# Software-pipelining the final phase: layer-norm, residual, transpose and sampling work interleaved across batches on the Scalar, Vector and Tensor engines

A Trainium2 kernel in raw Bass, reviewed for correctness before it was run.

## The reference

~~~python
import numpy as np
import jax
import jax.numpy as jnp
def _softmax(x, axis=-1):
    return jax.nn.softmax(x, axis=axis)
def _gelu(x):
    return jax.nn.gelu(x, approximate=True)
def _silu(x):
    return jax.nn.silu(x)
def _sigmoid(x):
    return jax.nn.sigmoid(x)
def _layernorm(x, axis=-1, eps=1e-05):
    m = jnp.mean(x, axis=axis, keepdims=True)
    v = jnp.var(x, axis=axis, keepdims=True)
    return (x - m) / jnp.sqrt(v + eps)
def _scatter_add(tgt, idx, src, axis=0):
    return tgt.at[idx].add(src)
def _segment_sum(src, seg, n):
    return jax.ops.segment_sum(src, seg, n)
kernel_name = 'mk_cond_resid_d4_seqx_r4_7ab9fc'
def setup_inputs(seed: int=0):
    np.random.seed(seed)
    _w = jnp.asarray
    def _rec_inputs():
        import jax
        import jax.numpy as jnp
        _rk = jax.random.key(seed)
        x = -1.394e-06 + 0.9999 * jax.random.normal(jax.random.fold_in(_rk, 1), (4, 512, 512), jnp.float32)
        _lenS = 512 - jax.random.randint(jax.random.fold_in(_rk, 7), (4,), 0, max(1, 512 // 4) + 1, jnp.int32)
        _lenS2 = 512 - jax.random.randint(jax.random.fold_in(_rk, 8), (4,), 0, max(1, 512 // 4) + 1, jnp.int32)
        cond_2048 = -0.00499425 + 1.0058 * jax.random.normal(jax.random.fold_in(_rk, 11), (4, 512), jnp.float32)
        return (x, cond_2048)
    x, cond_2048 = _rec_inputs()
    def _L0_cond_setup():
        import jax, jax.numpy as jnp
        import numpy as np
        B, T, D = (16, 128, 512)
        key = jax.random.key(seed)
        k0, k1, k2, k3 = jax.random.split(key, 4)
        scale = 1.0 / np.sqrt(D)
        return {'initial_state': jax.random.normal(k0, (B, D), jnp.float32), 'inputs': jax.random.normal(k1, (B, T, D), jnp.float32), 'W_ih': jax.random.normal(k2, (D, 3 * D), jnp.float32) * scale, 'W_hh': jax.random.normal(k3, (D, 3 * D), jnp.float32) * scale, 'b_ih': jnp.zeros((3 * D,), jnp.float32), 'b_hh': jnp.zeros((3 * D,), jnp.float32)}
    _L0_cond_all = _L0_cond_setup()
    _L0_cond_in = {k: v for k, v in _L0_cond_all.items() if k in ('W_ih', 'W_hh', 'b_ih', 'b_hh')}
    del _L0_cond_all
    def _L1_cond_setup():
        import jax, jax.numpy as jnp
        import numpy as np
        DT = 0.01
        EPSILON = 0.08
        ALPHA = 0.7
        BETA = 0.8
        CLAMP = 20.0
        B, T, N = (64, 128, 512)
        def _derivative(q, p, drive, coupling, bias):
            i_couple = jnp.tanh(q) @ coupling.T
            dq = q - q ** 3 / 3.0 - p + drive + i_couple + bias
            dp = EPSILON * (q + ALPHA - BETA * p)
            return (dq, dp)
        def _rk4_step(q, p, drive, coupling, bias):
            dq1, dp1 = _derivative(q, p, drive, coupling, bias)
            dq2, dp2 = _derivative(q + 0.5 * DT * dq1, p + 0.5 * DT * dp1, drive, coupling, bias)
            dq3, dp3 = _derivative(q + 0.5 * DT * dq2, p + 0.5 * DT * dp2, drive, coupling, bias)
            dq4, dp4 = _derivative(q + DT * dq3, p + DT * dp3, drive, coupling, bias)
            q_next = q + DT / 6.0 * (dq1 + 2 * dq2 + 2 * dq3 + dq4)
            p_next = p + DT / 6.0 * (dp1 + 2 * dp2 + 2 * dp3 + dp4)
            q_next = jnp.clip(q_next, -CLAMP, CLAMP)
            p_next = jnp.clip(p_next, -CLAMP, CLAMP)
            return (q_next, p_next)
        key = jax.random.key(seed)
        k1, k2, k3, k4 = jax.random.split(key, 4)
        return {'q0': jax.random.normal(k1, (B, N), dtype=jnp.float32), 'p0': jax.random.normal(k2, (B, N), dtype=jnp.float32), 'input_drive_seq': jax.random.normal(k3, (B, T, N), dtype=jnp.float32), 'coupling': jax.random.normal(k4, (N, N), dtype=jnp.float32) * 0.01, 'bias': jnp.zeros((N,), dtype=jnp.float32)}
    _L1_cond_all = _L1_cond_setup()
    _L1_cond_in = {k: v for k, v in _L1_cond_all.items() if k in ('coupling', 'bias')}
    del _L1_cond_all
    def _L2_cond_setup():
        import jax, jax.numpy as jnp
        import numpy as np
        NUM_BLOCKS = 8
        NUM_LAYERS = 4
        EPS = 1e-06
        key = jax.random.key(seed)
        ks = jax.random.split(key, 6)
        B, S, H = (4, 1024, 512)
        inputs = jax.random.normal(ks[0], (B, S, H), dtype=jnp.float32)
        query_vectors = jax.random.normal(ks[1], (NUM_LAYERS, H), dtype=jnp.float32) * 0.01
        lim = float(np.sqrt(6.0 / (H + H)))
        Wk = jax.random.uniform(ks[2], (H, H), minval=-lim, maxval=lim, dtype=jnp.float32)
        Wo = jax.random.uniform(ks[3], (H, H), minval=-lim, maxval=lim, dtype=jnp.float32)
        rms_weight = jnp.ones((H,), dtype=jnp.float32)
        ln_gamma = jnp.ones((H,), dtype=jnp.float32)
        ln_beta = jnp.zeros((H,), dtype=jnp.float32)
        return {'inputs': inputs, 'layer_idx': 1, 'rms_weight': rms_weight, 'query_vectors': query_vectors, 'Wk': Wk, 'Wo': Wo, 'ln_gamma': ln_gamma, 'ln_beta': ln_beta}
    _L2_cond_all = _L2_cond_setup()
    _L2_cond_in = {k: v for k, v in _L2_cond_all.items() if k in ('rms_weight', 'Wk', 'Wo', 'ln_gamma', 'ln_beta')}
    del _L2_cond_all
    def _L3_cond_setup():
        import jax, jax.numpy as jnp
        import numpy as np
        N, C, L_IN, L_OUT = (32, 64, 512, 512)
        key = jax.random.key(seed)
        k1, k2 = jax.random.split(key)
        inp = jax.random.normal(k1, (N, C, L_IN), dtype=jnp.float32)
        grid = jax.random.uniform(k2, (N, L_OUT), dtype=jnp.float32) * 2.0 - 1.0
        return {'input': inp, 'grid': grid, 'padding_mode': 1, 'align_corners': 1}
    _L3_cond_all = _L3_cond_setup()
    _L3_cond_in = {k: v for k, v in _L3_cond_all.items() if k in ()}
    del _L3_cond_all
    return {'x': x, 'cond_2048': cond_2048, 'L0_cond_W_ih': _L0_cond_in['W_ih'], 'L0_cond_W_hh': _L0_cond_in['W_hh'], 'L0_cond_b_ih': _L0_cond_in['b_ih'], 'L0_cond_b_hh': _L0_cond_in['b_hh'], 'L1_cond_coupling': _L1_cond_in['coupling'], 'L1_cond_bias': _L1_cond_in['bias'], 'L2_cond_rms_weight': _L2_cond_in['rms_weight'], 'L2_cond_Wk': _L2_cond_in['Wk'], 'L2_cond_Wo': _L2_cond_in['Wo'], 'L2_cond_ln_gamma': _L2_cond_in['ln_gamma'], 'L2_cond_ln_beta': _L2_cond_in['ln_beta']}
def reference(x, cond_2048, L0_cond_W_ih, L0_cond_W_hh, L0_cond_b_ih, L0_cond_b_hh, L1_cond_coupling, L1_cond_bias, L2_cond_rms_weight, L2_cond_Wk, L2_cond_Wo, L2_cond_ln_gamma, L2_cond_ln_beta):
    import jax
    import jax.numpy as jnp
    def _L0_cond_ref(initial_state, inputs, W_ih, W_hh, b_ih, b_hh):
        import jax, jax.numpy as jnp
        import numpy as np
        B, T, D = (16, 128, 512)
        def cell(h, x):
            gi = x @ W_ih + b_ih
            gh = h @ W_hh + b_hh
            i_r, i_z, i_n = jnp.split(gi, 3, axis=-1)
            h_r, h_z, h_n = jnp.split(gh, 3, axis=-1)
            r = jax.nn.sigmoid(i_r + h_r)
            z = jax.nn.sigmoid(i_z + h_z)
            n = jnp.tanh(i_n + r * h_n)
            h_new = (1.0 - z) * n + z * h
            return (h_new, h_new)
        xs = jnp.swapaxes(inputs, 0, 1)
        _, hs = jax.lax.scan(cell, initial_state, xs)
        return jnp.swapaxes(hs, 0, 1)
    def _L1_cond_ref(q0, p0, input_drive_seq, coupling, bias):
        import jax, jax.numpy as jnp
        import numpy as np
        DT = 0.01
        EPSILON = 0.08
        ALPHA = 0.7
        BETA = 0.8
        CLAMP = 20.0
        B, T, N = (64, 128, 512)
        def _derivative(q, p, drive, coupling, bias):
            i_couple = jnp.tanh(q) @ coupling.T
            dq = q - q ** 3 / 3.0 - p + drive + i_couple + bias
            dp = EPSILON * (q + ALPHA - BETA * p)
            return (dq, dp)
        def _rk4_step(q, p, drive, coupling, bias):
            dq1, dp1 = _derivative(q, p, drive, coupling, bias)
            dq2, dp2 = _derivative(q + 0.5 * DT * dq1, p + 0.5 * DT * dp1, drive, coupling, bias)
            dq3, dp3 = _derivative(q + 0.5 * DT * dq2, p + 0.5 * DT * dp2, drive, coupling, bias)
            dq4, dp4 = _derivative(q + DT * dq3, p + DT * dp3, drive, coupling, bias)
            q_next = q + DT / 6.0 * (dq1 + 2 * dq2 + 2 * dq3 + dq4)
            p_next = p + DT / 6.0 * (dp1 + 2 * dp2 + 2 * dp3 + dp4)
            q_next = jnp.clip(q_next, -CLAMP, CLAMP)
            p_next = jnp.clip(p_next, -CLAMP, CLAMP)
            return (q_next, p_next)
        drive_tbn = jnp.swapaxes(input_drive_seq, 0, 1)
        def scan_fn(carry, drive):
            q, p = carry
            q, p = _rk4_step(q, p, drive, coupling, bias)
            return ((q, p), q)
        (_, _), q_trace_tbn = jax.lax.scan(scan_fn, (q0, p0), drive_tbn)
        return jnp.swapaxes(q_trace_tbn, 0, 1)
    def _L2_cond_ref(inputs, layer_idx, rms_weight, query_vectors, Wk, Wo, ln_gamma, ln_beta):
        import jax, jax.numpy as jnp
        import numpy as np
        NUM_BLOCKS = 8
        NUM_LAYERS = 4
        EPS = 1e-06
        B, S, H = inputs.shape
        block_size = max(1, S // NUM_BLOCKS)
        n_blocks = S // block_size
        block_repr = inputs.reshape(B, n_blocks, block_size, H).sum(axis=2)
        keys = jnp.einsum('bnh,kh->bnk', block_repr, Wk)
        rms = jnp.sqrt(jnp.mean(keys * keys, axis=-1, keepdims=True) + EPS)
        keys = keys / rms * rms_weight
        q = query_vectors[layer_idx]
        scores = jnp.einsum('bnh,h->bn', keys, q)
        attn = jax.nn.softmax(scores, axis=-1)
        attended = jnp.einsum('bn,bnh->bh', attn, block_repr)
        attended = jnp.broadcast_to(attended[:, None, :], (B, S, H))
        proj = jnp.einsum('bsh,kh->bsk', attended, Wo)
        x = inputs + proj
        mu = jnp.mean(x, axis=-1, keepdims=True)
        var = jnp.mean((x - mu) ** 2, axis=-1, keepdims=True)
        out = (x - mu) / jnp.sqrt(var + EPS) * ln_gamma + ln_beta
        return out
    def _L3_cond_ref(input, grid, padding_mode, align_corners):
        import jax, jax.numpy as jnp
        import numpy as np
        N, C, L_IN, L_OUT = (32, 64, 512, 512)
        L = input.shape[2]
        if align_corners:
            ix = (grid + 1.0) * 0.5 * (L - 1)
        else:
            ix = ((grid + 1.0) * L - 1.0) * 0.5
        x0 = jnp.floor(ix)
        w1 = ix - x0
        w0 = 1.0 - w1
        i0 = x0.astype(jnp.int32)
        i1 = i0 + 1
        i0c = jnp.clip(i0, 0, L - 1)
        i1c = jnp.clip(i1, 0, L - 1)
        v0 = jnp.take_along_axis(input, i0c[:, None, :], axis=2)
        v1 = jnp.take_along_axis(input, i1c[:, None, :], axis=2)
        if padding_mode:
            return w0[:, None, :] * v0 + w1[:, None, :] * v1
        else:
            m0 = ((i0 >= 0) & (i0 < L)).astype(input.dtype)
            m1 = ((i1 >= 0) & (i1 < L)).astype(input.dtype)
            return (w0 * m0)[:, None, :] * v0 + (w1 * m1)[:, None, :] * v1
    x = x + _L0_cond_ref(cond_2048, x, L0_cond_W_ih, L0_cond_W_hh, L0_cond_b_ih, L0_cond_b_hh)
    x = x + _L1_cond_ref(cond_2048, cond_2048, x, L1_cond_coupling, L1_cond_bias)
    x = x + _L2_cond_ref(x, 1, L2_cond_rms_weight, cond_2048, L2_cond_Wk, L2_cond_Wo, L2_cond_ln_gamma, L2_cond_ln_beta)
    x = x + _L3_cond_ref(x, cond_2048, 1, 1)
    return x
_drawn_inputs = setup_inputs
def setup_inputs(seed=0):
    import zlib
    import numpy as np
    out = dict(_drawn_inputs(seed))
    spreads = {'L0_cond_b_ih': (0.0, 0.1),
     'L0_cond_b_hh': (0.0, 0.1),
     'L1_cond_bias': (0.0, 0.1),
     'L2_cond_rms_weight': (1.0, 0.2),
     'L2_cond_ln_gamma': (1.0, 0.2),
     'L2_cond_ln_beta': (0.0, 0.1)}
    factors = {}
    for name, (base, spread) in spreads.items():
        noise = np.random.default_rng([zlib.crc32(name.encode()), seed]).standard_normal(out[name].shape)
        drawn = base * np.exp(spread * noise) if base else spread * noise
        out[name] = jnp.asarray(drawn.astype(out[name].dtype))
    for name, factor in factors.items():
        out[name] = (out[name] * factor).astype(out[name].dtype)
    return out
~~~

## The kernel before

This version passed the check below.

Parts that the change does not touch are left out, as marked.

~~~python
import math
import concourse.bass as bass
from concourse import mybir
from contextlib import ExitStack
fp32 = mybir.dt.float32
fp16 = mybir.dt.float16
i32 = mybir.dt.int32
ALU = mybir.AluOpType
ACT = mybir.ActivationFunctionType
AX = mybir.AxisListType
B, T, D = 4, 512, 512
P = 128
K = D // P
KB = K * B
G3 = 3 * K
GC = G3 * B
DT, EPS, ALPHA, BETA, CLAMP = 0.01, 0.08, 0.7, 0.8, 20.0
STEP = [DT / 2, DT / 2, DT, DT / 6]
BLOCKS, L2_EPS = 8, 1e-6
BLOCK = T // BLOCKS
def recovery_sums():
    def vec(p=0.0, q1=0.0, q2=0.0, q3=0.0, q4=0.0, one=0.0):
# ... lines 23 to 41 left out
UNROLL = 4
HALVES = 2
HK, HC = K // HALVES, KB // HALVES
GATE_ORDER = list(range(2 * K, 3 * K)) + list(range(0, 2 * K))
GATES_AFTER = [range(0, K), range(K, 2 * K), range(2 * K, G3), range(0)]
# ... lines 47 to 55 left out
def build(nc, x, cond, W_ih, W_hh, b_ih, b_hh, coupling, fhn_bias, rms_w, Wk, Wo, ln_g, ln_b, out):
    ctx = ExitStack()
    with ctx:
        def sb(name, shape, dt=fp32):
            return ctx.enter_context(nc.sbuf_tensor(name, shape, dt))
        def ps(name, shape, dt=fp32):
            return ctx.enter_context(nc.psum_tensor(name, shape, dt))
        def sem(name):
            return ctx.enter_context(nc.semaphore(name))
# ... lines 65 to 72 left out
        NS = KB + 2 * G3 + K
# ... lines 74 to 158 left out
        NB = B * BLOCKS
# ... lines 160 to 221 left out
        normed_ready, scaled_ready, shifted_ready, x3_ready = sem("normed_ready"), sem("scaled_ready"), sem("shifted_ready"), sem("x3_ready")
        x3_turned, x3T_ready, sample_mm, final_ready = sem("x3_turned"), sem("x3T_ready"), sem("sample_mm"), sem("final_ready")
        block = ctx.enter_context(nc.Block())
        @block.sync
        def _(sp):
# ... lines 227 to 244 left out
            for e in range(B * K):
                sp.wait_ge(final_ready, e + 1)
                sp.dma_start(out[e // K, (e % K) * P:(e % K + 1) * P, :], normed[:, e // K % 2, e % K, :]).then_inc(out_sem[e % (2 * K)], 16)
            for place in range(2 * K):
                sp.wait_ge(out_sem[place], 16 * (B // 2))
        @block.gpsimd
        def _(pool):
            pool.memset(ident[:, :], 0.0).then_inc(ident_raw, 1)
            pool.wait_ge(ident_raw, 1)
            pool.affine_select(out=ident[:, :], in_=ident[:, :], compare_op=ALU.not_equal, fill=1.0, base=0,
                               pattern=[[-1, P]], channel_multiplier=1).then_inc(ident_ready, 1)
            sums_of = recovery_sums()
# ... lines 257 to 267 left out
            def next_drive(v, t_next):
                pool.wait_ge(h_ready, v)
                pool.tensor_tensor(x1[:, :], xT_all[:, t_next + 1, :, :].rearrange("p k b -> p (k b)"), h[:, :],
                                   ALU.add).then_inc(x1_ready, 1)
                pool.wait_ge(x1_ready, v)
                pool.tensor_tensor(uscaled[:, :], x1[:, :], scol[:, :], ALU.mult).then_inc(uscaled_ready, 1)
                pool.wait_ge(uscaled_ready, v)
                pool.tensor_tensor(uhat[:, :], uscaled[:, :], bhat[:, :], ALU.add).then_inc(uhat_ready, 1)
                pool.wait_ge(uhat_ready, v)
                pool.tensor_tensor(udrive[:, 0:3, :], konst[:, 0:3, :],
                                   uhat[:, :].unsqueeze(1).broadcast_to([P, 3, KB]), ALU.add).then_inc(udrive_ready, 1)
            def start_sums(v):
                pool.wait_ge(phat_ready, v)
# ... lines 281 to 283 left out
                pool.wait_ge(psum_p_ready, v)
                pool.tensor_tensor(sums0[:, :, :], psum_p[:, :, :], udrive[:, :, :], ALU.add).then_inc(sums0_ready, 1)
            pool.wait_ge(whh_ready, 1)
            pool.wait_ge(cpl_ready, 1)
# ... lines 288 to 290 left out
            def step(at, u):
# ... lines 292 to 298 left out
                pool.wait_ge(term_ready[0], now)
                pool.tensor_tensor(sums[:, :, :], sums0[:, :, :], term[:, :, :], ALU.add).then_inc(sums_ready[0], 1)
                for s, lo in ((1, 1), (2, 2), (3, 2)):
                    pool.wait_ge(qhat_ready[s], now)
# ... lines 303 to 307 left out
                    pool.tensor_tensor(sums[:, lo:4, :], sums[:, lo:4, :], term[:, lo:4, :],
                                       ALU.add).then_inc(sums_ready[s], 1)
                    if s == 1:
                        pool.wait_ge(x2_ready, now)
# ... lines 312 to 325 left out
            for b in range(B):
                for n in range(K):
                    e = b * K + n
                    pool.wait_ge(normed_ready, e + 1)
                    pool.tensor_tensor(x3[:, b % 2, n, :], normed[:, b % 2, n, :], gamma_row, ALU.mult).then_inc(scaled_ready, 1)
                    pool.wait_ge(scaled_ready, e + 1)
                    pool.tensor_tensor(x3[:, b % 2, n, :], x3[:, b % 2, n, :], beta_row, ALU.add).then_inc(shifted_ready, 1)
        @block.scalar
        def _(act):
# ... lines 335 to 340 left out
            for b in range(B):
# ... lines 342 to 345 left out
                for n in range(G3):
                    e = b * G3 + n
                    act.wait_ge(gi_mm, e + 1)
                    act.activation(gi[:, b, n, 0:T], pwork[e % 3][:, :], ACT.Identity,
                                   bias=bias3[:, 2, n:n + 1]).then_inc(gi_done, 1)
            k_gate, k_prod, k_half, k_full, k_sixth = [act.alloc_register(f"act_scale{i}") for i in range(5)]
            for n, r in enumerate((k_gate, k_prod, k_half, k_full, k_sixth)):
                act.reg_load(r, kap[0:1, n:n + 1].bitcast(i32))
            k_h = act.alloc_register("act_scale_h")
            act.reg_load(k_h, scale[0:1, 2:3].bitcast(i32))
            k_stage = [k_half, k_half, k_full, k_sixth]
            def gate_input(v, g, read):
                if read is not None:
                    act.wait_ge(z_sum, read)
                act.activation(gate_base[:, KB:3 * KB].rearrange("p (n b) -> p n b", b=B),
                               gi[:, :, 0:2 * K, g].rearrange("p b n -> p n b"), ACT.Copy,
                               scale=k_prod).then_inc(gibase_ready, 1)
            def sigmoid_r(v):
                act.wait_ge(nr_sum, v)
                act.activation(rz[:, 0:KB], gates[:, KB:2 * KB], ACT.Sigmoid, scale=k_gate).then_inc(r_ready, 1)
            def sigmoid_z(v):
                act.wait_ge(z_sum, v)
                act.activation(rz[:, KB:2 * KB], gates[:, 2 * KB:3 * KB], ACT.Sigmoid, scale=k_gate).then_inc(z_ready, 1)
            def candidate(v):
                act.wait_ge(narg_ready, v)
                act.activation(cand[:, :], narg[:, :], ACT.Tanh).then_inc(cand_ready, 1)
            def h_high(v, made):
                act.wait_ge(h_ready, made)
                act.activation(hpart[:, :, 0, :], h[:, :].rearrange("p (k b) -> p k b", b=B), ACT.Copy,
                               scale=k_h).then_inc(h_hi, 1)
            act.wait_ge(clear_ready, 1)
            act.wait_ge(hn_base_ready, 1)
            for v in (1, 2):
                gate_input(v, v - 1, v - 1 if v > 1 else None)
                sigmoid_r(v)
                candidate(v)
# ... lines 382 to 386 left out
            def step(at, u):
                now, tail, gru = at(u + 1), at(u + 2), at(u + 3)
                gate_input(gru, tail, tail)
                for s in range(4):
                    for a in range(HALVES):
                        act.wait_ge(stage_sum[s][a], now)
                        act.activation(tpart[:, (s + 1) % 2, a * HK:(a + 1) * HK, 0, :], qt[:, a, :].rearrange("p (k b) -> p k b", b=B),
                                       ACT.Tanh, scale=k_stage[s])
                        act.activation(tfull[:, a * HC:(a + 1) * HC], qt[:, a, :], ACT.Tanh,
                                       scale=k_stage[s]).then_inc(tanh_ready[s][a], 1)
                    if s < 3:
                        act.activation(sq[:, s + 1, :].rearrange("p (a c) -> p a c", a=HALVES), qt, ACT.Square,
                                       scale=k_stage[s]).then_inc(sq_ready[s + 1], 1)
                        act.activation(qhat[:, s + 1, :].rearrange("p (a c) -> p a c", a=HALVES), qt, ACT.Copy,
                                       scale=STEP[s]).then_inc(qhat_ready[s + 1], 1)
                    else:
                        act.activation(q1raw[:, :].rearrange("p (a c) -> p a c", a=HALVES), qt, ACT.Copy,
                                       scale=k_stage[s]).then_inc(q1raw_ready, 1)
                        act.activation(sq[:, 0, :].rearrange("p (a c) -> p a c", a=HALVES), qt, ACT.Square,
                                       scale=k_stage[s]).then_inc(sq_ready[0], 1)
                        h_high(at(u + 4), gru)
                    if s == 1:
                        sigmoid_r(gru)
                    if s == 2:
                        candidate(gru)
                        sigmoid_z(gru)
            with act.Fori(0, T - UNROLL + 1, UNROLL) as t:
                at = counts(act, t)
                for u in range(UNROLL):
                    step(at, u)
            for k in range(2 * K):
                act.wait_ge(mats_turned, k + 1)
                act.activation(wkT[:, k, :] if k < K else woT[:, k - K, :], bounce[k % 4], ACT.Copy).then_inc(mats_ready, 1)
            for b in range(B):
                for k in range(K):
                    act.activation(spread[:, b, k, :], grid[:, b, :], ACT.Abs, bias=feature[:, k:k + 1]).then_inc(dist_ready, 1)
            act.wait_ge(keys_mm, 1)
            act.activation(scratch[0:NB, :], pwork[0][0:NB, :], ACT.Square, accum_out=sumsq[:, :]).then_inc(sumsq_ready, 1)
            act.wait_ge(var_ready, 1)
            act.activation(root[0:NB, 0:1], newton[0:NB, 0, 0:1], ACT.Sqrt).then_inc(root_ready, 1)
            act.wait_ge(sexp_in, 1)
            act.activation(srow[:, 2, :, :], srow[:, 1, :, :], ACT.Exp).then_inc(sexp_ready, 1)
            act.wait_ge(proj_mm, 1)
            act.activation(proj4, pwork[2][0:B, :], ACT.Copy).then_inc(proj4_ready, 1)
            for b in range(B):
                act.wait_ge(projb_mm, b + 1)
                act.activation(projb[:, b, :], bounce[b], ACT.Copy).then_inc(projb_ready, 1)
            def rows_out(b):
                for n in range(K):
                    e = b * K + n
                    act.wait_ge(x2_turned, e + 1)
                    if b >= 2:
                        act.wait_ge(x3_ready, e - 2 * K + 1)
                    act.activation(x2s[b % 2][:, n, :], bounce[e % 2], ACT.Copy).then_inc(x2s_ready, 1)
            rows_out(0)
            def deviation(b):
                act.wait_ge(lnvar_ready, b + 1)
                act.activation(root[:, :], newton[:, 0, :], ACT.Sqrt).then_inc(lnroot_ready, 1)
            deviation(0)
            for b in range(B):
                act.wait_ge(rstd_ready, b + 1)
                for n in range(K):
                    e = b * K + n
                    if b >= 2:
                        act.wait_ge(out_sem[e % (2 * K)], 16)
                    act.activation(normed[:, b % 2, n, :], ytile[:, n, :], ACT.Identity, bias=shift[:, b % 2, n:n + 1],
                                   scale=rstd[:, b % 2, n:n + 1]).then_inc(normed_ready, 1)
                if b + 1 < B:
                    rows_out(b + 1)
                    deviation(b + 1)
                for n in range(K):
                    e = b * K + n
                    act.wait_ge(x3_turned, e + 1)
                    if e >= 2:
                        act.wait_ge(sample_mm, e - 1)
                    act.activation(x3T[:, e % 2, :, :].rearrange("p k t -> p (k t)"), bounce[2 + e % 2], ACT.Copy).then_inc(x3T_ready, 1)
        @block.vector
        def _(dve):
            done = [0]
            def link(ins):
                done[0] += 1
                ins.then_inc(setup, 1)
                dve.wait_ge(setup, done[0])
            def turn_x(b):
                for n in range(K):
                    e = b * K + n
                    dve.wait_ge(turned, e + 1)
                    dve.tensor_copy(xT[:, n * P:(n + 1) * P, :, b].rearrange("p t k -> p k t"),
                                    bounce[e % 4].rearrange("p (k t) -> p k t", k=K)).then_inc(xT_ready, 1)
            dve.wait_ge(small_turned, 1)
            link(dve.tensor_copy(condT[:, :, :].rearrange("p k b -> p b k"),
                                 pwork[0][:, 0:KB].rearrange("p (b k) -> p b k", k=K)))
            link(dve.tensor_copy(bias3[:, 0:2, :].rearrange("p a n -> p (a n)"), pwork[0][:, KB:KB + 2 * G3]))
            link(dve.tensor_copy(fbias[:, :], pwork[0][:, KB + 2 * G3:NS]))
            link(dve.tensor_copy(bias3[:, 2, :], bias3[:, 0, :]))
            dve.tensor_tensor(bias3[:, 2, 0:2 * K], bias3[:, 0, 0:2 * K], bias3[:, 1, 0:2 * K],
                              ALU.add).then_inc(consts_ready, 1)
            dve.tensor_reduce(amax[:, 2:3], condT[:, :, :].rearrange("p k b -> p (k b)"), AX.X, ALU.max,
                              apply_absolute_value=True).then_inc(amax_ready, 1)
            turn_x(0)
            dve.wait_ge(in_whh, 16)
            dve.tensor_reduce(amax[:, 0:1], w_row, AX.XY, ALU.max, apply_absolute_value=True).then_inc(amax_ready, 1)
            dve.wait_ge(in_c, 16)
            dve.tensor_reduce(amax[:, 1:2], c_row, AX.XY, ALU.max, apply_absolute_value=True).then_inc(amax_ready, 1)
# ... lines 491 to 493 left out
            link(dve.tensor_scalar(pow2[:, :].bitcast(i32), amaxa[:, :].bitcast(i32), 0x7F800000, None, ALU.bitwise_and))
            link(dve.reciprocal(scale[:, :], pow2[:, :]))
            link(dve.tensor_scalar(scale[:, :], scale[:, :], 2.0 ** 14, None, ALU.mult))
            s_w, s_c, s_h = scale[:, 0:1], scale[:, 1:2], scale[:, 2:3]
            link(dve.tensor_tensor(kap[:, 1:2], s_w, s_h, ALU.mult))
            link(dve.reciprocal(kap[:, 0:1], kap[:, 1:2]))
# ... lines 500 to 525 left out
            for k in range(K):
                dve.wait_ge(cturned, k + 1)
                link(dve.tensor_scalar(cpl[:, 0, k, :], bounce[k], s_c, None, ALU.mult))
                ins = dve.scalar_tensor_tensor(cpl[:, 1, k, :], bounce[k], s_c, cpl[:, 0, k, :],
                                               ALU.mult, ALU.subtract)
            ins.then_inc(cpl_ready, 1)
# ... lines 532 to 544 left out
            def sum_nr(v):
                dve.wait_ge(gibase_ready, v)
                dve.wait_ge(nr_mm, v)
                dve.tensor_reduce(gates[:, 0:2 * KB], gate3[0].rearrange("p s c -> p c s")[:, 0:2 * KB, :],
                                  AX.X, ALU.add).then_inc(nr_sum, 1)
            def sum_z(v):
                dve.wait_ge(z_mm, v)
                dve.tensor_reduce(gates[:, 2 * KB:3 * KB], gate3[1].rearrange("p s c -> p c s")[:, 0:KB, :],
                                  AX.X, ALU.add).then_inc(z_sum, 1)
            def reset(v):
                dve.wait_ge(r_ready, v)
                dve.tensor_tensor(gated[:, :], gates[:, 0:KB], rz[:, 0:KB], ALU.mult).then_inc(gated_ready, 1)
            def argument(v, g):
                dve.wait_ge(gated_ready, v)
                dve.scalar_tensor_tensor(narg[:, :].rearrange("p (k b) -> p k b", b=B),
                                         gated[:, :].rearrange("p (k b) -> p k b", b=B), kap[:, 0:1],
                                         gi[:, :, 2 * K:3 * K, g].rearrange("p b n -> p n b"),
                                         ALU.mult, ALU.add).then_inc(narg_ready, 1)
            def difference(v):
                dve.wait_ge(cand_ready, v)
# ... lines 565 to 569 left out
            def new_h(v, read=None):
                if read is not None:
                    dve.wait_ge(x1_ready, read)
                dve.wait_ge(zdiff_ready, v)
                dve.tensor_tensor(h[:, :], zdiff[:, :], cand[:, :], ALU.add).then_inc(h_ready, 1)
            dve.wait_ge(in_rows, 80)
            for c1, c2, o1, o2 in ((1.0, 0.5, ALU.add, ALU.mult), (D - 1.0, 0.0, ALU.mult, ALU.max), (D - 1.0, None, ALU.min, None)):
                ins = (dve.tensor_scalar(grid, grid, c1, c2, o1, o2) if o2 else dve.tensor_scalar(grid, grid, c1, None, o1))
                link(ins)
            for v in (1, 2):
# ... lines 580 to 586 left out
                weigh(v)
                new_h(v, v - 1 if v > 1 else None)
                dve.wait_ge(h_ready, v)
            dve.tensor_tensor(sq[:, 0, :], q1[:, :], q1[:, :], ALU.mult).then_inc(sq_ready[0], 1)
# ... lines 591 to 599 left out
            def window(at, u, s, first=False):
                now, tail, gru = at(u + 1), at(u + 2), at(u + 3)
                if s == 0:
# ... lines 603 to 606 left out
                    dve.tensor_scalar(sqkept[:, :], sq[:, 0, :], CLAMP * CLAMP, -3.0 * (1 + 1 / STEP[0]),
                                      ALU.min, ALU.add).then_inc(sqkept_ready, 1)
                    if not first:
                        h_low(gru)
# ... lines 611 to 614 left out
                    dve.scalar_tensor_tensor(stage_base, cub[:, :], negc3[:, :], drive0[:, :],
                                             ALU.mult, ALU.add).then_inc(base_ready[0], 1)
                else:
                    dve.wait_ge(qhat_ready[s], now)
                    dve.scalar_tensor_tensor(cub[:, :].rearrange("p (a c) -> p a c", a=HALVES),
                                             sq[:, s, :].rearrange("p (a c) -> p a c", a=HALVES), -3.0, qt,
                                             ALU.add, ALU.mult).then_inc(cub_ready[s], 1)
                    if s == 3:
                        difference(gru)
                    dve.wait_ge(sums_ready[s if s == 3 else s - 1], now)
                    dve.wait_ge(cub_ready[s], now)
                    dve.scalar_tensor_tensor(stage_base, cub[:, :], -STEP[s - 1] / 3, sums[:, s - 1, :],
                                             ALU.mult, ALU.add).then_inc(base_ready[s], 1)
                    if s == 2:
                        sum_nr(gru)
# ... lines 630 to 632 left out
                for a in range(HALVES):
                    dve.wait_ge(stage_mm[s][a], now)
                    dve.tensor_reduce(qt[:, a, :], stage3[a].rearrange("p s c -> p c s")[:, 0:HC, :],
                                      AX.X, ALU.add).then_inc(stage_sum[s][a], 1)
                    if s == 3 and a == 0:
                        dve.tensor_scalar(phat[:, :], sums[:, 3, :], clampc[:, 0:1], clampc[:, 1:2],
                                          ALU.min, ALU.max).then_inc(phat_ready, 1)
                if s == 0:
                    dve.tensor_tensor(xT_all[:, at(u), :, :].rearrange("p k b -> p (k b)"), x1keep[:, :], q1[:, :],
                                      ALU.add).then_inc(x2_ready, 1)
                if s == 2:
                    reset(gru)
# ... lines 645 to 665 left out
            dve.wait_ge(x1keep_ready, T)
            dve.tensor_tensor(xT[:, T - 1, :, :].rearrange("p k b -> p (k b)"), x1keep[:, :], q1[:, :],
                              ALU.add).then_inc(x2_ready, 1)
            dve.wait_ge(x2_ready, T + 1)
            for n in range(BLOCKS):
                dve.tensor_reduce(blk[:, :, :, n], xT[:, n * BLOCK:(n + 1) * BLOCK, :, :].rearrange("p t k b -> p k b t"),
                                  AX.X, ALU.add).then_inc(blk_ready, 1)
            made = [0]
            def then(ins):
                made[0] += 1
                ins.then_inc(l2, 1)
                dve.wait_ge(l2, made[0])
            def rsqrt(rows_n, cols, var_done, root_sem, v, out_ap):
                dve.wait_ge(root_sem, v)
                a, r, w = newton[0:rows_n, 0, 0:cols], newton[0:rows_n, 1, 0:cols], newton[0:rows_n, 2, 0:cols]
                then(dve.reciprocal(r, root[0:rows_n, 0:cols]))
                then(dve.tensor_tensor(w, r, r, ALU.mult))
                then(dve.tensor_tensor(w, w, a, ALU.mult))
                then(dve.tensor_scalar(w, w, -0.5, 1.5, ALU.mult, ALU.add))
                then(dve.tensor_tensor(out_ap, r, w, ALU.mult))
            then(dve.tensor_tensor(keyq[0:NB, :], rms_row[0:NB, :], query_row[0:NB, :], ALU.mult))
            dve.wait_ge(sumsq_ready, 1)
            then(dve.tensor_tensor(scratch[0:NB, :], pwork[0][0:NB, :], keyq[0:NB, :], ALU.mult))
            then(dve.tensor_reduce(dot[:, :], scratch[0:NB, :], AX.X, ALU.add))
            dve.tensor_scalar(newton[0:NB, 0, 0:1], sumsq[:, :], 1.0 / D, L2_EPS, ALU.mult, ALU.add).then_inc(var_ready, 1)
            rsqrt(NB, 1, None, root_ready, 1, newton[0:NB, 1, 1:2])
            dve.tensor_tensor(score[:, :], dot[:, :], newton[0:NB, 1, 1:2], ALU.mult).then_inc(score_ready, 1)
            dve.wait_ge(srow_mm, 1)
            then(dve.tensor_copy(srow[:, 0, :, :].rearrange("p b n -> p (b n)"), pscore[0:1, 0:NB]))
            then(dve.tensor_reduce(smax[:, 0, :], srow[:, 0, :, :], AX.X, ALU.max))
            dve.tensor_tensor(srow[:, 1, :, :], srow[:, 0, :, :], smax[:, 0, :].unsqueeze(2).broadcast_to([1, B, BLOCKS]),
                              ALU.subtract).then_inc(sexp_in, 1)
            dve.wait_ge(sexp_ready, 1)
            then(dve.tensor_reduce(smax[:, 1, :], srow[:, 2, :, :], AX.X, ALU.add))
            then(dve.reciprocal(smax[:, 2, :], smax[:, 1, :]))
            dve.tensor_tensor(srow[:, 3, :, :], srow[:, 2, :, :], smax[:, 2, :].unsqueeze(2).broadcast_to([1, B, BLOCKS]),
                              ALU.mult).then_inc(attn_ready, 1)
            dve.wait_ge(attn_mm, 1)
            then(dve.tensor_tensor(weighted[:, :, :, :].rearrange("p k b n -> p k (b n)"),
                                   blk[:, :, :, :].rearrange("p k b n -> p k (b n)"),
                                   pwork[1][:, 0:NB].unsqueeze(1).broadcast_to([P, K, NB]), ALU.mult))
            dve.tensor_reduce(att[:, :, :], weighted[:, :, :, :], AX.X, ALU.add).then_inc(att_ready, 1)
            def turn_to_weights(b):
                for k in range(K):
                    e = b * K + k
                    dve.wait_ge(dist_ready, e + 1)
                    dve.tensor_scalar(spread[:, b, k, :], spread[:, b, k, :], 1.0, 1.0, ALU.min, ALU.subtract).then_inc(spread_ready, 1)
            def moments_of(b):
                if b == 0:
                    dve.wait_ge(mats_ready, 2 * K)
                    dve.wait_ge(proj_mm, 1)
                dve.wait_ge(projb_ready, b + 1)
                for n in range(K):
                    e = b * K + n
                    dve.wait_ge(x2s_ready, e + 1)
                    if b >= 1:
                        dve.wait_ge(normed_ready, e - K + 1)
                    dve.tensor_tensor(ytile[:, n, :], x2s[b % 2][:, n, :], projb[:, b, :], ALU.add).then_inc(y_ready, 1)
                    dve.wait_ge(y_ready, e + 1)
                    then(dve.bn_stats(stats[:, :], ytile[:, n, :]))
                    then(dve.bn_aggr(moments[:, b % 2, n, :], stats[:, :]))
            def scale_of(b):
                dve.tensor_scalar(newton[:, 0, :], moments[:, b % 2, :, 1], L2_EPS, None, ALU.add).then_inc(lnvar_ready, 1)
                rsqrt(P, K, None, lnroot_ready, b + 1, rstd[:, b % 2, :])
                dve.scalar_tensor_tensor(shift[:, b % 2, :], moments[:, b % 2, :, 0], -1.0, rstd[:, b % 2, :],
                                         ALU.mult, ALU.mult).then_inc(rstd_ready, 1)
                dve.wait_ge(rstd_ready, b + 1)
            for b in range(B):
                turn_to_weights(b)
            moments_of(0)
            scale_of(0)
            for b in range(B):
                for n in range(K):
                    e = b * K + n
                    dve.wait_ge(shifted_ready, e + 1)
                    dve.tensor_tensor(x3[:, b % 2, n, :], x3[:, b % 2, n, :], x2s[b % 2][:, n, :], ALU.add).then_inc(x3_ready, 1)
                if b + 1 < B:
                    moments_of(b + 1)
                    scale_of(b + 1)
                for n in range(K):
                    e = b * K + n
                    dve.wait_ge(x3_ready, e + 1)
                    dve.wait_ge(sample_mm, e + 1)
                    dve.tensor_tensor(normed[:, b % 2, n, :], x3[:, b % 2, n, :], pwork[e % 2][:, :],
                                      ALU.subtract).then_inc(final_ready, 1)
        @block.tensor
        def _(pe):
            pe.wait_ge(ident_ready, 1)
            def turn_x(b):
                pe.wait_ge(in_x[b % 2], 16 * (b // 2 + 1))
                for n in range(K):
                    e = b * K + n
                    if e >= 4:
                        pe.wait_ge(xT_ready, e - 3)
                    if b == 1:
                        pe.wait_ge(cpl_ready, 1)
                    for k in range(K):
                        mm = pe.transpose(bounce[e % 4][:, k * P:(k + 1) * P], xrow[:, b % 2, n, k * P:(k + 1) * P],
                                          ident[:, :])
                    mm.then_inc(turned, 1)
            def inputs_of_gates(b):
                pe.wait_ge(xT_ready, K * (b + 1))
                for n in range(G3):
                    e = b * G3 + n
                    if e >= 3:
                        pe.wait_ge(gi_done, e - 2)
                    for k in range(K):
                        mm = pe.matmul(pwork[e % 3][:, :], wih[:, k, n * P:(n + 1) * P], xT[:, 0:T, k, b],
                                       start=(k == 0), stop=(k == K - 1))
                    mm.then_inc(gi_mm, 1)
            pe.wait_ge(in_small, 64)
            pe.transpose(pwork[0][:, 0:NS], small, ident[0:NS, 0:NS]).then_inc(small_turned, 1)
            turn_x(0)
            pe.wait_ge(consts_ready, 1)
# ... lines 780 to 782 left out
            for k in range(K):
                pe.wait_ge(xT_ready, k + 1)
                for n in range(K):
                    mm = pe.transpose(bounce[k][:, n * P:(n + 1) * P], c_row[:, n, k * P:(k + 1) * P], ident[:, :])
                mm.then_inc(cturned, 1)
            for b in range(1, B):
                turn_x(b)
                inputs_of_gates(b)
            def gates_mm(c):
                n = GATE_ORDER[c]
                part, col, last = (0, c * B, 2 * K - 1) if c < 2 * K else (1, (c - 2 * K) * B, G3 - 1)
                for k in range(K):
                    for w in range(2):
                        mm = pe.matmul(gate_out[part][:, :, col:col + B], whh[:, w, k, n * P:(n + 1) * P],
                                       hpart[:, k, :, :], start=(col == 0 and k == 0 and w == 0),
                                       stop=(c == last and k == K - 1 and w == 1), skip_group_check=True)
                if c == 2 * K - 1:
                    mm.then_inc(nr_mm, 1)
                if c == G3 - 1:
                    mm.then_inc(z_mm, 1)
            pe.wait_ge(whh_ready, 1)
            pe.wait_ge(gi_done, B * G3)
# ... lines 805 to 808 left out
            def stage_products(s, ks, ns):
                for n in ns:
                    a, col = n // HK, n % HK * B
                    for k in ks:
                        for w in range(2):
                            mm = pe.matmul(stage_out[a][:, :, col:col + B], cpl[:, w, k, n * P:(n + 1) * P],
                                           tpart[:, s % 2, k, :, :], start=(col == 0 and k == 0 and w == 0),
                                           stop=(n % HK == HK - 1 and k == K - 1 and w == 1), skip_group_check=True)
                return mm
            k_first, k_second = range(HK), range(HK, K)
            def step(at, u):
# ... lines 820 to 836 left out
            for k in range(2 * K):
                if k == 0:
                    pe.wait_ge(stage_sum[3][1], T)
                if k >= 4:
                    pe.wait_ge(mats_ready, k - 3)
                for n in range(K):
                    row = wk_row if k < K else wo_row
                    mm = pe.transpose(bounce[k % 4][:, n * P:(n + 1) * P], row[:, n, (k % K) * P:(k % K + 1) * P], ident[:, :])
                mm.then_inc(mats_turned, 1)
            pe.wait_ge(blk_ready, BLOCKS)
            pe.wait_ge(mats_ready, 2 * K)
            for k in range(K):
                mm = pe.matmul(pwork[0][0:NB, :], blk[:, k, :, :].rearrange("p b n -> p (b n)"), wkT[:, k, :],
                               start=(k == 0), stop=(k == K - 1))
            mm.then_inc(keys_mm, 1)
            pe.wait_ge(score_ready, 1)
            pe.matmul(pscore[0:1, 0:NB], score[:, :], ident[0:NB, 0:NB], start=True, stop=True).then_inc(srow_mm, 1)
            pe.wait_ge(pick_ready, 2)
            pe.wait_ge(attn_ready, 1)
            pe.matmul(pwork[1][:, 0:NB], onerow[:, :], srow[:, 3, :, :].rearrange("p b n -> p (b n)"),
                      start=True, stop=True).then_inc(attn_mm, 1)
            pe.wait_ge(att_ready, 1)
            for k in range(K):
                mm = pe.matmul(pwork[2][0:B, :], att[:, k, :], woT[:, k, :], start=(k == 0), stop=(k == K - 1))
            mm.then_inc(proj_mm, 1)
            pe.wait_ge(proj4_ready, 1)
            for b in range(B):
                pe.matmul(bounce[b], pick[:, b, :], proj4, start=True, stop=True).then_inc(projb_mm, 1)
            def turn_x2(b):
                for n in range(K):
                    e = b * K + n
                    if e < 2:
                        pe.wait_ge(projb_ready, B)
                    else:
                        pe.wait_ge(x2s_ready, e - 1)
                    for k in range(K):
                        mm = pe.transpose(bounce[e % 2][:, k * P:(k + 1) * P], xT[:, n * P:(n + 1) * P, k, b], ident[:, :])
                    mm.then_inc(x2_turned, 1)
            turn_x2(0)
            for b in range(B):
                if b + 1 < B:
                    turn_x2(b + 1)
                for n in range(K):
                    e = b * K + n
                    pe.wait_ge(x3_ready, e + 1)
                    if e >= 2:
                        pe.wait_ge(x3T_ready, e - 1)
                    for k in range(K):
                        mm = pe.transpose(bounce[2 + e % 2][:, k * P:(k + 1) * P], x3[:, b % 2, n, k * P:(k + 1) * P], ident[:, :])
                    mm.then_inc(x3_turned, 1)
                    pe.wait_ge(x3T_ready, e + 1)
                    if e >= 2:
                        pe.wait_ge(final_ready, e - 1)
                    pe.wait_ge(spread_ready, K * (b + 1))
                    for k in range(K):
                        mm = pe.matmul(pwork[e % 2][:, :], x3T[:, e % 2, k, :], spread[:, b, k, :],
                                       start=(k == 0), stop=(k == K - 1))
                    mm.then_inc(sample_mm, 1)
_INS = ['x', 'cond_2048', 'L0_cond_W_ih', 'L0_cond_W_hh', 'L0_cond_b_ih', 'L0_cond_b_hh', 'L1_cond_coupling',
        'L1_cond_bias', 'L2_cond_rms_weight', 'L2_cond_Wk', 'L2_cond_Wo', 'L2_cond_ln_gamma', 'L2_cond_ln_beta']
_OUTS = [((B, T, D), 'float32')]
def kernel(**inputs):
    import numpy as _np
    import concourse.bacc as _bacc
    from concourse import mybir as _mybir
    from concourse.bass_utils import run_bass_kernel_spmd as _run
    nc = _bacc.Bacc("TRN2", target_bir_lowering=False, num_devices=1)
    arrays, args = {}, []
    for name in _INS:
        a = _np.ascontiguousarray(inputs[name])
        arrays[f"in_{name}_dram"] = a
        args.append(nc.dram_tensor(f"in_{name}_dram", a.shape, _mybir.dt.from_np(a.dtype), kind="ExternalInput").ap())
    for i, (shape, dtype) in enumerate(_OUTS):
        dt = _mybir.dt.from_np(_np.dtype(dtype))
        args.append(nc.dram_tensor(f"out_{i}_dram", shape, dt, kind="ExternalOutput").ap())
    build(nc, *args)
    r = _run(nc, [arrays], core_ids=[0])
    got = tuple(r.results[0][f"out_{i}_dram"] for i in range(len(_OUTS)))
    return got[0]
~~~

## The change

The last phase (L2 layer norm, residual, L3 linear sampling, output) ran batch by batch, so engines idled at each batch boundary. The change splits the per-batch helpers into per-row-tile ones (`row_out`, `normalize`, `moments_of(b, n)`, `add_x2`, `turn_x2(b, n)`, `turn_x3`). While tile `e` is sampled, tile `e+4` is normalised and tile `e+8` is transposed out of `xT` and measured. The sampling weights of batches 1 to 3 are also built one batch at a time inside this pipeline instead of all up front. Arithmetic, buffers and semaphores stay the same; only the issue order moves.

~~~diff
--- before.py
+++ after.py
@@ -416,11 +416,12 @@
                     step(at, u)
             for k in range(2 * K):
                 act.wait_ge(mats_turned, k + 1)
                 act.activation(wkT[:, k, :] if k < K else woT[:, k - K, :], bounce[k % 4], ACT.Copy).then_inc(mats_ready, 1)
-            for b in range(B):
+            def distances(b):
                 for k in range(K):
                     act.activation(spread[:, b, k, :], grid[:, b, :], ACT.Abs, bias=feature[:, k:k + 1]).then_inc(dist_ready, 1)
+            distances(0)
             act.wait_ge(keys_mm, 1)
             act.activation(scratch[0:NB, :], pwork[0][0:NB, :], ACT.Square, accum_out=sumsq[:, :]).then_inc(sumsq_ready, 1)
             act.wait_ge(var_ready, 1)
             act.activation(root[0:NB, 0:1], newton[0:NB, 0, 0:1], ACT.Sqrt).then_inc(root_ready, 1)
@@ -430,37 +431,46 @@
             act.activation(proj4, pwork[2][0:B, :], ACT.Copy).then_inc(proj4_ready, 1)
             for b in range(B):
                 act.wait_ge(projb_mm, b + 1)
                 act.activation(projb[:, b, :], bounce[b], ACT.Copy).then_inc(projb_ready, 1)
-            def rows_out(b):
-                for n in range(K):
-                    e = b * K + n
-                    act.wait_ge(x2_turned, e + 1)
-                    if b >= 2:
-                        act.wait_ge(x3_ready, e - 2 * K + 1)
-                    act.activation(x2s[b % 2][:, n, :], bounce[e % 2], ACT.Copy).then_inc(x2s_ready, 1)
-            rows_out(0)
+            def row_out(b, n):
+                e = b * K + n
+                act.wait_ge(x2_turned, e + 1)
+                if b >= 2:
+                    act.wait_ge(x3_ready, e - 2 * K + 1)
+                act.activation(x2s[b % 2][:, n, :], bounce[e % 2], ACT.Copy).then_inc(x2s_ready, 1)
             def deviation(b):
                 act.wait_ge(lnvar_ready, b + 1)
                 act.activation(root[:, :], newton[:, 0, :], ACT.Sqrt).then_inc(lnroot_ready, 1)
+            def normalize(b, n):
+                e = b * K + n
+                act.wait_ge(rstd_ready, b + 1)
+                if b >= 2:
+                    act.wait_ge(out_sem[e % (2 * K)], 16)
+                act.activation(normed[:, b % 2, n, :], ytile[:, n, :], ACT.Identity, bias=shift[:, b % 2, n:n + 1],
+                               scale=rstd[:, b % 2, n:n + 1]).then_inc(normed_ready, 1)
+            for n in range(K):
+                row_out(0, n)
             deviation(0)
+            for n in range(K):
+                normalize(0, n)
+                row_out(1, n)
+            deviation(1)
+            distances(1)
             for b in range(B):
-                act.wait_ge(rstd_ready, b + 1)
-                for n in range(K):
-                    e = b * K + n
-                    if b >= 2:
-                        act.wait_ge(out_sem[e % (2 * K)], 16)
-                    act.activation(normed[:, b % 2, n, :], ytile[:, n, :], ACT.Identity, bias=shift[:, b % 2, n:n + 1],
-                                   scale=rstd[:, b % 2, n:n + 1]).then_inc(normed_ready, 1)
-                if b + 1 < B:
-                    rows_out(b + 1)
-                    deviation(b + 1)
                 for n in range(K):
                     e = b * K + n
                     act.wait_ge(x3_turned, e + 1)
                     if e >= 2:
                         act.wait_ge(sample_mm, e - 1)
                     act.activation(x3T[:, e % 2, :, :].rearrange("p k t -> p (k t)"), bounce[2 + e % 2], ACT.Copy).then_inc(x3T_ready, 1)
+                    if b + 1 < B:
+                        normalize(b + 1, n)
+                    if b + 2 < B:
+                        row_out(b + 2, n)
+                if b + 2 < B:
+                    deviation(b + 2)
+                    distances(b + 2)
         @block.vector
         def _(dve):
             done = [0]
             def link(ins):
@@ -709,46 +719,53 @@
                 for k in range(K):
                     e = b * K + k
                     dve.wait_ge(dist_ready, e + 1)
                     dve.tensor_scalar(spread[:, b, k, :], spread[:, b, k, :], 1.0, 1.0, ALU.min, ALU.subtract).then_inc(spread_ready, 1)
-            def moments_of(b):
-                if b == 0:
-                    dve.wait_ge(mats_ready, 2 * K)
-                    dve.wait_ge(proj_mm, 1)
+            def moments_of(b, n):
+                e = b * K + n
                 dve.wait_ge(projb_ready, b + 1)
-                for n in range(K):
-                    e = b * K + n
-                    dve.wait_ge(x2s_ready, e + 1)
-                    if b >= 1:
-                        dve.wait_ge(normed_ready, e - K + 1)
-                    dve.tensor_tensor(ytile[:, n, :], x2s[b % 2][:, n, :], projb[:, b, :], ALU.add).then_inc(y_ready, 1)
-                    dve.wait_ge(y_ready, e + 1)
-                    then(dve.bn_stats(stats[:, :], ytile[:, n, :]))
-                    then(dve.bn_aggr(moments[:, b % 2, n, :], stats[:, :]))
+                dve.wait_ge(x2s_ready, e + 1)
+                if b >= 1:
+                    dve.wait_ge(normed_ready, e - K + 1)
+                dve.tensor_tensor(ytile[:, n, :], x2s[b % 2][:, n, :], projb[:, b, :], ALU.add).then_inc(y_ready, 1)
+                dve.wait_ge(y_ready, e + 1)
+                then(dve.bn_stats(stats[:, :], ytile[:, n, :]))
+                then(dve.bn_aggr(moments[:, b % 2, n, :], stats[:, :]))
             def scale_of(b):
                 dve.tensor_scalar(newton[:, 0, :], moments[:, b % 2, :, 1], L2_EPS, None, ALU.add).then_inc(lnvar_ready, 1)
                 rsqrt(P, K, None, lnroot_ready, b + 1, rstd[:, b % 2, :])
                 dve.scalar_tensor_tensor(shift[:, b % 2, :], moments[:, b % 2, :, 0], -1.0, rstd[:, b % 2, :],
                                          ALU.mult, ALU.mult).then_inc(rstd_ready, 1)
                 dve.wait_ge(rstd_ready, b + 1)
-            for b in range(B):
-                turn_to_weights(b)
-            moments_of(0)
+            def add_x2(b, n):
+                e = b * K + n
+                dve.wait_ge(shifted_ready, e + 1)
+                dve.tensor_tensor(x3[:, b % 2, n, :], x3[:, b % 2, n, :], x2s[b % 2][:, n, :], ALU.add).then_inc(x3_ready, 1)
+            turn_to_weights(0)
+            dve.wait_ge(mats_ready, 2 * K)
+            dve.wait_ge(proj_mm, 1)
+            for n in range(K):
+                moments_of(0, n)
             scale_of(0)
+            for n in range(K):
+                moments_of(1, n)
+                add_x2(0, n)
+            scale_of(1)
+            turn_to_weights(1)
             for b in range(B):
                 for n in range(K):
                     e = b * K + n
-                    dve.wait_ge(shifted_ready, e + 1)
-                    dve.tensor_tensor(x3[:, b % 2, n, :], x3[:, b % 2, n, :], x2s[b % 2][:, n, :], ALU.add).then_inc(x3_ready, 1)
-                if b + 1 < B:
-                    moments_of(b + 1)
-                    scale_of(b + 1)
-                for n in range(K):
-                    e = b * K + n
+                    if b + 1 < B:
+                        add_x2(b + 1, n)
+                    if b + 2 < B:
+                        moments_of(b + 2, n)
                     dve.wait_ge(x3_ready, e + 1)
                     dve.wait_ge(sample_mm, e + 1)
                     dve.tensor_tensor(normed[:, b % 2, n, :], x3[:, b % 2, n, :], pwork[e % 2][:, :],
                                       ALU.subtract).then_inc(final_ready, 1)
+                if b + 2 < B:
+                    scale_of(b + 2)
+                    turn_to_weights(b + 2)
         @block.tensor
         def _(pe):
             pe.wait_ge(ident_ready, 1)
             def turn_x(b):
@@ -861,38 +878,45 @@
             mm.then_inc(proj_mm, 1)
             pe.wait_ge(proj4_ready, 1)
             for b in range(B):
                 pe.matmul(bounce[b], pick[:, b, :], proj4, start=True, stop=True).then_inc(projb_mm, 1)
-            def turn_x2(b):
+            def turn_x2(b, n):
+                e = b * K + n
+                if e < 2:
+                    pe.wait_ge(projb_ready, B)
+                else:
+                    pe.wait_ge(x2s_ready, e - 1)
+                for k in range(K):
+                    mm = pe.transpose(bounce[e % 2][:, k * P:(k + 1) * P], xT[:, n * P:(n + 1) * P, k, b], ident[:, :])
+                mm.then_inc(x2_turned, 1)
+            def turn_x3(e):
+                b, n = divmod(e, K)
+                pe.wait_ge(x3_ready, e + 1)
+                if e >= 2:
+                    pe.wait_ge(x3T_ready, e - 1)
+                for k in range(K):
+                    mm = pe.transpose(bounce[2 + e % 2][:, k * P:(k + 1) * P], x3[:, b % 2, n, k * P:(k + 1) * P], ident[:, :])
+                mm.then_inc(x3_turned, 1)
+            for b in range(2):
                 for n in range(K):
-                    e = b * K + n
-                    if e < 2:
-                        pe.wait_ge(projb_ready, B)
-                    else:
-                        pe.wait_ge(x2s_ready, e - 1)
-                    for k in range(K):
-                        mm = pe.transpose(bounce[e % 2][:, k * P:(k + 1) * P], xT[:, n * P:(n + 1) * P, k, b], ident[:, :])
-                    mm.then_inc(x2_turned, 1)
-            turn_x2(0)
-            for b in range(B):
-                if b + 1 < B:
-                    turn_x2(b + 1)
-                for n in range(K):
-                    e = b * K + n
-                    pe.wait_ge(x3_ready, e + 1)
-                    if e >= 2:
-                        pe.wait_ge(x3T_ready, e - 1)
-                    for k in range(K):
-                        mm = pe.transpose(bounce[2 + e % 2][:, k * P:(k + 1) * P], x3[:, b % 2, n, k * P:(k + 1) * P], ident[:, :])
-                    mm.then_inc(x3_turned, 1)
-                    pe.wait_ge(x3T_ready, e + 1)
-                    if e >= 2:
-                        pe.wait_ge(final_ready, e - 1)
-                    pe.wait_ge(spread_ready, K * (b + 1))
-                    for k in range(K):
-                        mm = pe.matmul(pwork[e % 2][:, :], x3T[:, e % 2, k, :], spread[:, b, k, :],
-                                       start=(k == 0), stop=(k == K - 1))
-                    mm.then_inc(sample_mm, 1)
+                    turn_x2(b, n)
+            turn_x3(0)
+            for e in range(B * K):
+                b, n = divmod(e, K)
+                if n < K - 1:
+                    turn_x3(e + 1)
+                if b + 2 < B:
+                    turn_x2(b + 2, n)
+                pe.wait_ge(x3T_ready, e + 1)
+                if e >= 2:
+                    pe.wait_ge(final_ready, e - 1)
+                pe.wait_ge(spread_ready, K * (b + 1))
+                for k in range(K):
+                    mm = pe.matmul(pwork[e % 2][:, :], x3T[:, e % 2, k, :], spread[:, b, k, :],
+                                   start=(k == 0), stop=(k == K - 1))
+                mm.then_inc(sample_mm, 1)
+                if n == K - 1 and b + 1 < B:
+                    turn_x3(e + 1)
 _INS = ['x', 'cond_2048', 'L0_cond_W_ih', 'L0_cond_W_hh', 'L0_cond_b_ih', 'L0_cond_b_hh', 'L1_cond_coupling',
         'L1_cond_bias', 'L2_cond_rms_weight', 'L2_cond_Wk', 'L2_cond_Wo', 'L2_cond_ln_gamma', 'L2_cond_ln_beta']
 _OUTS = [((B, T, D), 'float32')]
 def kernel(**inputs):
~~~

## The check

The check is the build for the chip, then a run in the instruction-level simulator with its race detector on. The run must end, and the outputs must be finite and agree with the reference within bounds. The ways it can end:

A. it passes
B. a data race: two accesses to the same memory (SBUF, PSUM or DRAM) that nothing orders, a PSUM bank conflict among them
C. a semaphore race: a wait that different increments can meet, or an increment or clear that is not ordered with a wait and can change what the wait sees
D. deadlock or hang: instructions wait on each other for ever, whether the build finds the cycle, the simulator stops, or the run times out
E. NaN or inf turns up in an output or on the way
F. wrong values: finite, but they differ from the reference by more than the check allows
G. a read of memory that was never written or still holds another tile's data, or an access out of bounds
H. the build refuses the kernel: no space, an operand or instruction that the hardware rules do not allow, or a check of the builder such as low-precision accumulation
I. the chip stops the program with an error

## The review, before the run

Notation: e = 4b+n, with 16 tiles. Each touched semaphore except `out_sem` has one incrementing engine, and its increments still come in order of e or b. Totals per semaphore are unchanged.

**Deadlock, the first risk of a reorder.**
- Prologue: PE issues T2(0..7), then `turn_x3(0)`. T2(7) needs `x2s_ready` 6. ACT reaches that after `normalize(0,1); row_out(1,1)`, which needs only `rstd_ready` 1 and `x2_turned` 6.
- DVE `moments_of(1,n)` needs `x2s_ready` 5+n and `normed_ready` n+1. ACT supplies both in the same trip.
- Steady trip e on PE: `turn_x3(e+1)` needs `x3_ready` e+2. All of batch b was added during DVE loop b-1, or in the prologue.
- T2(e+8) needs `x2s_ready` e+7, which is `row_out(e+6)` in ACT trip e-2.
- ACT trip e: the x3T copy needs `x3_turned` e+1 and `sample_mm` e-1. `normalize(e+4)` needs `rstd_ready` for its batch. `row_out(e+8)` needs T2(e+8), which PE issues before sample(e).
- Boundary e=3→4: after sample(3), `turn_x3(4)` needs `x3_ready` 5, given in DVE trip 0. `scale_of(2)` follows final(3) and meets ACT's `deviation(2)`. `distances(2)` then feeds `turn_to_weights(2)`, and `spread_ready` 12 exists before PE trip 8. Batch 3 works the same way, with 16 before trip 12. No cycle found.

**Buffer reuse.**
- `ytile[n]`: `normalize(e-4)` reads before moments(e) writes; `dve.wait_ge(normed_ready, e - K + 1)` orders them.
- `x2s[b%2][n]`: `act.wait_ge(x3_ready, e - 2 * K + 1)` follows `add_x2(e-8)`, its last reader.
- `normed` and `x3` slots: `normalize(e)` waits `out_sem[e % 8]` ≥ 16, so output DMA(e-8) is done. Therefore final(e-8), sample(e-8) and the x3 transpose are done too, and Pool inherits this through `normed_ready`.
- `out_sem`: the second DMA of a place is downstream of that same wait, so two never overlap on one semaphore.
- `rstd`/`shift`: `scale_of(2)` overwrites slot 0 after waiting `normed_ready` 8, and `scale_of(3)` overwrites slot 1 after 12. Both exceed the readers' counts of 4 and 8.
- `newton`/`root`: the `lnvar_ready`/`lnroot_ready` handshake still alternates strictly.
- `x3T[e%2]`: `sample_mm` e-1 protects it.

**PSUM.**
- `bounce[0/1]` carry only x2 and `bounce[2/3]` only x3. Rewrites wait `x2s_ready` e-1 and `x3T_ready` e-1. The first x3 use of banks 2 and 3 follows `projb_ready` B.
- `pwork[e%2]` waits `final_ready` e-1.
- The four sampling matmuls of a tile stay contiguous, so no accumulation group is split.

**Same-engine dependencies.** The VectorE page warns that program order does not make a same-engine read-after-write safe. The new code keeps the waits: `y_ready`, `then(...)`, `rstd_ready`, and `x3_ready` e+1 before the final subtract.

**Numerics.** Each tile goes through the same operations. Weights min(|d|,1)-1 are negative and the final subtracts them, as before.

**Least trusted place.** `distances(1..3)` now read `grid` and `feature` long after the tail buffers start being written. Previously DVE waited for all 16 `dist_ready` counts before its first `ytile` write; now it waits for 4. If `ytile`, `x2s`, `normed` or `x3` shared storage with `grid`, this would be a race or wrong values.

The allocations are not shown, so no line closes this fully. A rough budget argues against it. `gi` alone is about 96 KiB per partition and is dead by then, with `whh` and `cpl` dead too, so the tail need not borrow the 8 KiB of `grid`. `gamma_row` and `beta_row`, apparently loaded with `grid` under `in_rows`, must stay live to the end anyway. Writing `spread` later is safe in itself, because its storage already had to be free earlier.

Chances: A 86%, B 5%, C 1%, D 3%, E 0.5%, F 3%, G 1%, H 0.5%, I 0%.

Forecast: A.

## The result

The version passed the check.

## Which parts matter

Each of these was run through the same check:

- the change without its part at lines 751 to 894 (from `@block.tensor`) of the kernel before: deadlocked ("DeadlockException: Deadlock detected! / simulate(): machine quiescent with 17 timeline(s) still parked — deadlock: /   core 0 I-2011: parked on SemWait { wait: SyncWait { sync_type: semaphore, id: 241, ant_name: Some("x2s_ready"), wait_mode: sem_ge_imm, wait_value: Some(9), wait_reg: None }, receive_overhead_ns: 11 }")

## Why

The result is a pass. One run with a part left out is shown, and it shows one place on which the pass depends: the issue order on the Tensor engine. Tiles are counted as e = 4b+n.

**Tensor engine order against the new Scalar order.** In the new Scalar loop, trip e copies x3T(e), normalises e+4, runs `row_out` for e+8, and only then reaches x3T(e+1). `row_out` waits `act.wait_ge(x2_turned, e + 1)` for its own tile. The Tensor engine must therefore transpose tile e+8 before it blocks on the x3T of tile e+1. The new code does so: `turn_x2(b + 2, n)` stands ahead of `pe.wait_ge(x3T_ready, e + 1)` in the same trip. Its own wait, `x2s_ready` e+7, is met in Scalar trip e-2 (in the prologue for e = 0 and 1).

The run without the Tensor part keeps the old order. There `turn_x2(2)` stands at the head of batch 1, behind all four samples of batch 0.
- Counted by hand, the Scalar engine copies x3T(0), normalises tile 4 and parks in `row_out(2, 0)` on `x2_turned` 9.
- x3T(1) comes later in Scalar order. The Tensor engine, at tile 1 of batch 0, waits `x3T_ready` 2. Its transposes of tile 8 come later in its own order.
- Each holds what the other needs.
- In trip 0 the Vector engine's `moments_of(2, 0)` precedes its final subtract and waits `x2s_ready` 9. That is the reported semaphore and value.

The message does not name an engine. The old `turn_x2` has the same wait at tile 10, but the count puts the Tensor engine short of it. The other parked timelines are not printed.

The margin is thin. Placing `turn_x2` for e+8 behind the `x3T_ready` wait of tile e+1 would close the same cycle (not run).

**Vector engine.** `moments_of(b + 2, n)` now stands before the final of trip e. It needs `x2s_ready` e+9 and `normed_ready` e+5, both given in Scalar trip e without that final. The sample of tile e needs no later final than that of e-1: `pe.wait_ge(final_ready, e - 1)` asks for the final of e-2, and at tiles 4 and 8 the x3T copy stands behind a `deviation` whose `scale_of` follows the final of e-1.

**Buffers.**
- `ytile[n]` is shared by all batches; `dve.wait_ge(normed_ready, e - K + 1)` holds each write until the previous batch has read it. Without that wait, the order would rest on `row_out` of tile e, whose `x2s_ready` the write also waits for, being issued after `normalize` of tile e-4 on the Scalar engine (not run).
- `x2s` slots wait for `x3_ready` e-7, so `add_x2` of e-8 has read them.
- `normed` and `x3` slots are freed by `act.wait_ge(out_sem[e % (2 * K)], 16)`. It implies that the store of e-8, and so its subtract and sample, is done. The second store on a place comes after that wait, so the two never overlap on one semaphore.
- `rstd` and `shift` slots are rewritten after `normed_ready` 8 and 12; their readers finish at 4 and 8.

**PSUM.** `bounce[0]` and `bounce[1]` carry x2 tiles, `bounce[2]` and `bounce[3]` carry x3 tiles. Each rewrite waits for the copy of two tiles earlier. The four sampling matmuls of a tile stay together.

**Later weights.** `distances(1)` to `distances(3)` read `grid` and `feature` later than before. Their storage is allocated in lines left out. The full pass, with the race detector on, shows no conflict there, but no printed line explains it.

The runs do not settle whether the Scalar part or the Vector part alone would fail, nor whether the change is faster.

## On a chip

No chip run is shown. The PSUM page says that two engines on the same bank and quadrant at once raise an error and can corrupt data; the waits order each reuse of a tile, but the bank placement of `bounce` and `pwork` is in lines left out. Whether the overlap saves time is also open, since no timing is shown.

## The review in hindsight

The review was right. The step that decided it was tracing the three engines trip by trip, above all: "`row_out(e+8)` needs T2(e+8), which PE issues before sample(e)." The run with the old Tensor order deadlocked on that dependence.

It listed deadlock first but gave it 3% and named the storage of `grid` as the least trusted place. For a reorder across several in-order queues, the position of `turn_x2` was the more fragile point. The review did not state how little slack it has, or that the old Tensor order would deadlock with the new Scalar and Vector order.

The rough budget for `grid` was a plausibility argument, and the review said so. Those allocations are in lines left out, so it could not have closed the point by reading.

## What to carry to other kernels

When work is moved earlier on one in-order engine, list for each trip what that engine now waits for, and check that every producer issues it before any wait of its own that depends, directly or through other engines, on what that engine does later. Check engine queues coupled by semaphores together when one of them is reordered: here the new Scalar and Vector order with the old Tensor order deadlocked. Unchanged semaphore totals do not show that an order is free of cycles. For each reused slot, compare the count its writer waits for with the count its last reader reaches.
